# A change to a kernel

A Trainium2 kernel in raw Bass. Each change is traced through the code before it is run; then its result is given, and at the end why.

## The kernel

This version passes the check below. Parts that the changes do not touch are left out, as marked.

~~~python
from contextlib import ExitStack
import numpy as np
import concourse.bass as bass
from concourse import mybir
ALU = mybir.AluOpType
ACT = mybir.ActivationFunctionType
AX = mybir.AxisListType
F32 = mybir.dt.float32
F32R = mybir.dt.float32r
BF16 = mybir.dt.bfloat16
I32 = mybir.dt.int32
U32 = mybir.dt.uint32
P = 128
EPS = 1e-5
HEADS = 8
DH = 64
SCALE = 1.0 / (DH ** 0.5 * float(np.log(20)))
def spread_blocks(sp, blocks, rows, landed):
    for a in range(4):
        sp.dma_start(blocks[a * 32:(a + 1) * 32], rows[:, bass.ts(a, P)]).then_inc(landed, 16)
def turn_blocks(nc, turned, blocks):
    return nc.vector.transpose(turned.rearrange("p c (i q) -> p q c i", q=4),
                               blocks.rearrange("p q (i c) -> p q c i", c=turned.shape[1]))
def part_sum(part):
    return 32 if part == 2 else 16
def load_part(sp, weights, part, w, landed):
    f = weights["f"][part]
    if part < 2:
        sp.dma_start(f[:, :, :], w.rearrange("(p c) h -> p c h", p=P)).then_inc(landed, 16)
        return
    m = f.shape[1] - 1
    H = w.shape[0]
    sp.dma_start(f[:, 0:m, :], w[0:m * P].rearrange("(m p) n -> p m n", p=P)).then_inc(landed, 16)
    sp.dma_start(f[0:H - m * P, m, :], w[m * P:H]).then_inc(landed, 16)
def split_high(nc, weights, part, p, made):
    f, hi = weights["f"][part], weights["hi"][p][part]
    if part < 2:
        nc.scalar.activation(hi[:, :, :], f[:, :, :], ACT.Copy).then_inc(made, 1)
        return
    m, r = f.shape[1] - 1, weights["last_rows"]
    nc.scalar.activation(hi[:, 0:m, :], f[:, 0:m, :], ACT.Copy).then_inc(made, 1)
    nc.scalar.activation(hi[0:r, m, :], f[0:r, m, :], ACT.Copy).then_inc(made, 1)
def split_low(nc, weights, part, p, made):
    f, hi, lo = weights["f"][part], weights["hi"][p][part], weights["lo"][p][part]
    if part < 2:
        nc.vector.tensor_tensor(lo[:, :, :], f[:, :, :], hi[:, :, :].bitcast(F32), ALU.subtract).then_inc(made, 1)
        return
    m, r = f.shape[1] - 1, weights["last_rows"]
    nc.vector.tensor_tensor(lo[:, 0:m, :], f[:, 0:m, :], hi[:, 0:m, :].bitcast(F32), ALU.subtract).then_inc(made, 1)
    nc.vector.tensor_tensor(lo[0:r, m, :], f[0:r, m, :], hi[0:r, m, :].bitcast(F32), ALU.subtract).then_inc(made, 1)
def attention_block(nc, ctx, dims, dram, keep):
    B, C, L = dims["B"], dims["C"], dims["L"]
    NH = B * HEADS
    NT = B * C // P
    KC = L // P
    def sb(name, shape, dt=F32):
        return ctx.enter_context(nc.sbuf_tensor(name, shape, dt))
    def sem(name):
        return ctx.enter_context(nc.semaphore(name))
# ... lines 60 to 62 left out
    E, H = dims["E"], dims["H"]
# ... lines 64 to 99 left out
    ps_max = ctx.enter_context(nc.psum_tensor("ps_max", [P, 2, L], F32))
    ps_s = ctx.enter_context(nc.psum_tensor("ps_s", [P, KC, L], F32))
    ps_o = [ctx.enter_context(nc.psum_tensor(f"ps_o{p}", [P, L], F32)) for p in range(2)]
# ... lines 103 to 161 left out
    def within(i, p, ahead=0):
        return not isinstance(i, int) or 0 <= 2 * i + p + ahead < NH
    block = ctx.enter_context(nc.Block("attention"))
    @block.sync
    def _(sp):
        def load(i, b):
            for p in range(2):
                if not isinstance(i, int) or i >= 1:
                    heads = 2 * i + (p - 1)
                    if not isinstance(i, int):
# ... lines 172 to 178 left out
                for half in head_rows:
                    sp.dma_start(kd[p][half, :], c_rows[2 * i + p]).then_inc(k_landed[p], 16)
            if not isinstance(i, int) or i >= 2:
                pairs = i - 1 if isinstance(i, int) else sp.snap(i - 1)
                sp.wait_ge(v_made, pairs)
# ... lines 184 to 186 left out
        def store(t, b, rows):
# ... lines 188 to 191 left out
            if not isinstance(t, int):
                sp.sem_inc(sp_passed, 1)
            if not isinstance(t, int) or t >= 2:
                sp.wait_ge(blocks_turned, turned)
            if not isinstance(t, int):
                sp.sem_inc(sp_passed, 1)
            spread_blocks(sp, x_blocks[b], x_hat[rows], blocks_landed if rows < 2 else last_landed)
            sp.dma_start(xn_rows[bass.ts(t, P), :], x_hat[rows][:, :]).then_inc(xhat_stored, 16)
        def load_x1(tiles):
            rows = dram["x"].rearrange("b (t p) l -> p (b t) l", p=P)
            sp.dma_start(x1[:, tiles, :], rows[:, tiles]).then_inc(x1_landed, 16)
# ... lines 203 to 227 left out
    def _(pool):
# ... lines 229 to 234 left out
        def inverse_sigma(made, count, mean_var, out):
            nc.gpsimd.tensor_scalar(var_e[:, :], mean_var[:, 1:2], EPS, None, ALU.add).then_inc(rstd_step, 1)
            pool.wait_ge(rstd_step, count * 2 + 1)
            nc.gpsimd.tensor_tensor(out[:, 0:1], var_e[:, :], minus_half[:, :], ALU.pow).then_inc(rstd_step, 1)
            pool.wait_ge(rstd_step, count * 2 + 2)
            pool.sem_inc(pool_passed, 1)
            nc.gpsimd.tensor_scalar(out[:, 1:2], mean_var[:, 0:1], out[:, 0:1], -1.0, ALU.mult,
                                    ALU.mult).then_inc(made, 1)
# ... lines 243 to 261 left out
        def add_attention(i):
            pool.wait_ge(attn_made, i + 1)
            nc.gpsimd.tensor_tensor(x1[:, i, :], x1[:, i, :], attn[:, :], ALU.add).then_inc(x1_made, 1)
            pool.wait_ge(x1_made, i + 1)
            pool.sem_inc(pool_passed, 1)
        def tile_sigma(t, calls):
            if not isinstance(t, int) or t >= 1:
                pool.wait_ge(xhat_made, t)
            pool.wait_ge(stats2_made, t + 1)
            pool.sem_inc(pool_passed, 1)
            inverse_sigma(rstd2_made, calls, mv2, rstd2)
        for n in range(3):
            queries(n // 2, n % 2, n)
        def pair(i, calls):
            later = within(i, 0, 3)
            if later:
                queries(i + 1, 1, calls)
            if isinstance(i, int) and i == 1:
                pool.wait_ge(x1_landed, 32)
            if not isinstance(i, int) or i >= 1:
                add_attention(i - 1)
            if within(i, 0, 4):
                queries(i + 2, 0, calls + 1)
            if not isinstance(i, int) or i >= 1:
                tile_sigma(i - 1, calls + 2 if within(i, 0, 4) else calls + 1 if later else calls)
        pair(0, 3)
# ... lines 288 to 296 left out
    def _(act):
        def highs(i, p):
            act.wait_ge(k_landed[p], 32 * (i + 1))
            if not isinstance(i, int) or i >= 1:
                act.wait_ge(s_ready, 2 * (2 * i + p - 1))
            nc.scalar.activation(k_hl[p][:, :], kd[p][:, :], ACT.Copy).then_inc(khi_made, 1)
            act.wait_ge(rstd_made, 2 * i + p + 1)
            act.wait_ge(x_landed[p], 32 * (i + 1))
            nc.scalar.activation(q_hi[p][:, :], xd[p][:, :], ACT.Identity, scale=rstd[p][:, 0:1],
                                 bias=rstd[p][:, 1:2]).then_inc(qhi_made, 1)
            nc.scalar.activation(k_h1[p][0:DH, :], kd[p][0:DH, :], ACT.Copy).then_inc(kh1_made, 1)
        def max_row(i, p):
            act.wait_ge(row_ready, 2 * i + p + 1)
            nc.scalar.activation(q_lo[p][DH:DH + 1, :], ps_max[DH:DH + 1, 0, :], ACT.Copy).then_inc(row_made, 1)
        def exponents(i, p):
            if not isinstance(i, int) or i >= 1:
                act.wait_ge(pv_done, 2 * i + p - 1)
            for half in range(2):
                c = slice(half * KC // 2, (half + 1) * KC // 2)
                act.wait_ge(s_ready, 2 * (2 * i + p) + half + 1)
                act.sem_inc(act_passed, 1)
                nc.scalar.activation(probs[p][:, c, :], ps_s[:, c, :], ACT.Exp,
                                     scale=s_pair[:, bass.ts(i, 1)]).then_inc(exp_done, 1)
        def numerators(i, p):
            act.wait_ge(pv_done, 2 * i + p + 1)
            if not isinstance(i, int) or i >= 1:
                act.wait_ge(attn_made, i)
            rows = head_rows[p]
            nc.scalar.activation(numer[rows, :], ps_o[p][rows, :], ACT.Copy).then_inc(numer_made, 1)
        def tile_norm(t, b):
            act.wait_ge(rstd2_made, t + 1)
            if not isinstance(t, int) or t >= 1 and b < 2:
                act.wait_ge(xhat_stored, 16 * t)
                act.wait_ge(blocks_landed, 64 * t)
            nc.scalar.activation(x_hat[b][:, :], x1[:, bass.ts(t, 1), :].rearrange("p o l -> p (o l)"), ACT.Identity,
                                 scale=rstd2[:, 0:1], bias=rstd2[:, 1:2]).then_inc(xhat_made, 1)
        def tile_copy(t):
            act.wait_ge(blocks_turned, t + 1)
            nc.scalar.activation(xt[:, :, bass.ts(t, P)], x_turned[:, :, :], ACT.Copy).then_inc(xt_made, 1)
        def step(i, p, b):
            if within(i, p, -1):
                numerators(*((i - 1, 1) if p == 0 else (i, 0)))
            if within(i, p, 1):
                exponents(*((i, 1) if p == 0 else (i + 1, 0)))
            if within(i, p, 3):
                highs(*((i + 1, 1) if p == 0 else (i + 2, 0)))
            if within(i, p, 2):
                max_row(i + 1, p)
            if p == 0 and within(i, p, -4):
                tile_norm(i - 2, b)
            if p and within(i, p, -7):
                tile_copy(i - 3)
        def weights_high(part):
            act.wait_ge(w_landed[part], part_sum(part))
            split_high(nc, weights, part, 0, whi_made)
# ... lines 352 to 357 left out
        nc.scalar.activation(gate_t[:, :, :], ps_o[1][:, 0:KC * E].rearrange("p (c e) -> p c e", c=KC),
                             ACT.Copy).then_inc(gate_made, 1)
        max_row(0, 0)
        act.wait_ge(scale_made, 1)
# ... lines 362 to 380 left out
        def logits(q):
            act.wait_ge(logits_ready, q + 1)
            nc.scalar.activation(logits_t[:, bass.ts(q, L)], ps_max[0:E, q % 2, :], ACT.Copy).then_inc(logits_made, 1)
        logits(0)
        tile_copy(NT - 3)
# ... lines 386 to 391 left out
    def _(dve):
# ... lines 393 to 408 left out
        def head_stats(i, p):
            dve.wait_ge(x_landed[p], 32 * (i + 1))
            nc.vector.bn_stats(stats[p][:, :], xd[p][:, :]).then_inc(stats_raw, 1)
            if not isinstance(i, int) or i >= 1:
                dve.wait_ge(rstd_made, 2 * i + p - 1)
            dve.wait_ge(stats_raw, 2 * i + p + 1)
            dve.sem_inc(dve_passed, 1)
            nc.vector.bn_aggr(mv[p][:, :], stats[p][:, :]).then_inc(stats_made, 1)
        def values(i, b, turns):
            dve.wait_ge(rows_landed[b], 64 * (turns + 1))
            if not isinstance(i, int) or i >= 2:
                dve.wait_ge(pv_done, 2 * i - 2)
            for p in range(2):
                last = nc.vector.transpose(v_t[b][:, :, 2 * p, :].rearrange("p c (g j) -> p g c j", g=2),
                                           k_rows[b][:, 2 * p:2 * p + 2, :].rearrange("p g (j c) -> p g c j", c=KC))
            last.then_inc(v_made, 1)
        def take_max(i, p, half):
            dve.wait_ge(max_ready, 2 * (2 * i + p) + half + 1)
            nc.vector.tensor_reduce(qmax[p][:, 2 * half:2 * half + 2], ps_max[:, :, :], AX.X,
                                    ALU.max).then_inc(max_taken, 1)
        def spread_max(i, p):
            dve.wait_ge(max_taken, 2 * (2 * i + p) + 2)
            if not isinstance(i, int) or i >= 1 or p:
                dve.wait_ge(row_ready, 2 * i + p)
            nc.vector.tensor_tensor(diag[:, :, :], neg_ident[:, :].unsqueeze(1).to_broadcast([P, KC, P]),
                                    qmax[p][:, :].unsqueeze(2).to_broadcast([P, KC, P]),
                                    ALU.mult).then_inc(diag_made, 1)
        def turn_sums(i, p):
            dve.wait_ge(pv_done, 2 * i + p + 1)
            if not isinstance(i, int) or i >= 1:
                dve.wait_ge(recip_made, 2 * i - 1)
            nc.vector.transpose(sums_t[head_rows[p], :], ps_o[p][head_rows[1 - p], :]).then_inc(sums_turned, 1)
        def normalize(i):
            dve.wait_ge(sums_turned, 2 * i + 2)
            nc.vector.reciprocal(recip_col[:, :],
                                 sums_t[:, :].rearrange("p (b c) -> p b c", c=32)[:, :, 0]).then_inc(recip_made, 1)
            dve.wait_ge(recip_made, 2 * i + 1)
            nc.vector.transpose(recip[:, :],
                                recip_col[:, :].unsqueeze(2).to_broadcast([P, L // 32, 32])).then_inc(recip_made, 1)
            dve.wait_ge(recip_made, 2 * i + 2)
            dve.wait_ge(numer_made, 2 * i + 2)
            if not isinstance(i, int) or i >= 1:
                dve.wait_ge(x1_made, i)
            nc.vector.tensor_tensor(attn[:, :], numer[:, :], recip[:, :], ALU.mult).then_inc(attn_made, 1)
        def tile_stats(t):
            dve.wait_ge(x1_made, t + 1)
            if not isinstance(t, int) or t >= 1:
                dve.wait_ge(rstd2_made, t)
            nc.vector.bn_stats(stats2[:, :], x1[:, t, :]).then_inc(stats2_raw, 1)
            dve.wait_ge(stats2_raw, t + 1)
            dve.sem_inc(dve_passed, 1)
            nc.vector.bn_aggr(mv2[:, :], stats2[:, :]).then_inc(stats2_made, 1)
        def tile_turn(t, b):
            if isinstance(t, int) and t == NT - 1:
                dve.wait_ge(last_landed, 64)
            else:
                dve.wait_ge(blocks_landed, 64 * (t + 1))
            if not isinstance(t, int) or t >= 1:
                dve.wait_ge(xt_made, t)
            turn_blocks(nc, x_turned[:, :, :], x_blocks[b]).then_inc(blocks_turned, 1)
# ... lines 469 to 484 left out
        def step(i, p, b, turns):
            if within(i, p, -1):
                turn_sums(*((i - 1, 1) if p == 0 else (i, 0)))
            if within(i, p, 2):
                take_max(i + 1, p, 0)
            if within(i, p, 3):
                head_stats(*((i + 1, 1) if p == 0 else (i + 2, 0)))
            if within(i, p, 2):
                take_max(i + 1, p, 1)
                spread_max(i + 1, p)
            if p == 0 and within(i, p, -1):
                normalize(i - 1)
            if p and within(i, p, -2):
                tile_stats(i - 1)
            if p and within(i, p, -7):
                tile_turn(i - 3, 1 - b)
            if p and within(i, p, 1):
                values(i + 1, 1 - b, turns + b)
        for i in range(4):
# ... lines 504 to 509 left out
        def weights_low(part):
            dve.wait_ge(whi_made, part + 1)
            split_low(nc, weights, part, 0, wlo_made)
# ... lines 513 to 519 left out
        weights_low(1)
        tile_turn(NT - 3, 1)
        tile_stats(NT - 1)
        tile_turn(NT - 2, 0)
        dve.wait_ge(whi_made, 4)
        weights_low(2)
        tile_turn(NT - 1, 1)
    @block.tensor
    def _(pe):
        def max_scores(i, p, half):
            pe.wait_ge(klo_made, 2 * i + p + 1)
            pe.wait_ge(qhi_made, 2 * i + p + 1)
            if half or p or not isinstance(i, int) or i >= 1:
                pe.wait_ge(max_taken, 2 * (2 * i + p) + half)
            if half == 0 and (p or not isinstance(i, int) or i >= 1):
                pe.wait_ge(row_made, 2 * i + p)
            for j in range(2):
                last = nc.tensor.matmul(ps_max[:, j, :], q_hi[p][:, bass.ts(2 * half + j, P)], k_hl[p][:, :],
                                        start=True, stop=True)
            last.then_inc(max_ready, 1)
        def spread_row(i, p):
            pe.wait_ge(diag_made, 2 * i + p + 1)
            nc.tensor.matmul(ps_max[:, 0, :], ones_r[:, :], diag[:, :, :], start=True,
                             stop=True).then_inc(row_ready, 1)
        def chunk_keys(k, c, rows):
            return k[0:rows, c:L:KC]
        def scores_high(i, p):
            if p or not isinstance(i, int) or i >= 1:
                pe.wait_ge(exp_done, 2 * (2 * i + p))
            for c in range(KC):
                nc.tensor.matmul(ps_s[:, c, :], chunk_keys(k_hl[p], c, P), q_hi[p][:, :], start=True, stop=False)
        def scores_low(i, p):
            pe.wait_ge(row_made, 2 * i + p + 1)
            pe.wait_ge(kh1_made, 2 * i + p + 1)
            pe.wait_ge(qlo_made, 2 * i + p + 1)
            for c in range(KC):
                last = nc.tensor.matmul(ps_s[:, c, :], chunk_keys(k_h1[p], c, 96), q_lo[p][0:96, :],
                                        start=False, stop=True)
                if c % 2:
                    last.then_inc(s_ready, 1)
        def weigh_values(i, p, b, chunks):
            for c in chunks:
                if c == 0:
                    pe.wait_ge(v_made, i + 1)
                    if not isinstance(i, int) or i >= 1:
                        pe.wait_ge(numer_made, 2 * i + p - 1)
                        pe.wait_ge(sums_turned, 2 * i + p - 1)
                    elif p:
                        pe.wait_ge(gate_made, 1)
                if c % 2 == 0:
                    pe.wait_ge(exp_done, 2 * (2 * i + p) + c // 2 + 1)
                last = nc.tensor.matmul(ps_o[p][:, :], v_t[b][:, c, p:p + 2, :], probs[p][:, c, :], start=c == 0,
                                        stop=c == KC - 1)
            if KC - 1 in chunks:
                last.then_inc(pv_done, 1)
        def step(i, p, b, turns):
            following = (i, 1) if p == 0 else (i + 1, 0)
            if within(i, p, 1):
                scores_high(*following)
            if within(i, p, 2):
                max_scores(i + 1, p, 0)
            if within(i, p, 1):
                scores_low(*following)
            weigh_values(i, p, b, [0])
            if within(i, p, 2):
                max_scores(i + 1, p, 1)
            weigh_values(i, p, b, [1, 2, 3])
            if within(i, p, 2):
                spread_row(i + 1, p)
        pe.wait_ge(ident_made, 1)
        pe.wait_ge(consts_made, 7)
        max_scores(0, 0, 0)
        pe.wait_ge(gate_landed, 16)
        for c in range(KC):
            last = nc.tensor.transpose(ps_o[1][:, c * E:(c + 1) * E], gate_sb[:, c:L:KC], ident[0:E, 0:E])
        last.then_inc(gate_turned, 1)
        max_scores(0, 0, 1)
        spread_row(0, 0)
        scores_high(0, 0)
        max_scores(0, 1, 0)
        scores_low(0, 0)
        max_scores(0, 1, 1)
        spread_row(0, 1)
        for i in range(4):
            step(i, 0, i % 2, i // 2)
            step(i, 1, i % 2, i // 2)
        with pe.Fori(0, (NT - 6) // 2) as k:
            for b in range(2):
                step(k * 2 + (4 + b), 0, b, k + 2)
                step(k * 2 + (4 + b), 1, b, k + 2)
        for i in range(NT - 2, NT):
            step(i, 0, i % 2, i // 2)
            step(i, 1, i % 2, i // 2)
        pe.wait_ge(row_made, NH)
        for q in range(dims["early_logits"]):
            pe.wait_ge(xt_made, (q + 1) * (L // P))
            if q >= 2:
                pe.wait_ge(logits_made, q - 1)
            for c in range(KC):
                last = nc.tensor.matmul(ps_max[0:E, q % 2, :], gate_t[:, c, :], xt[:, c, bass.ts(q, L)], start=c == 0,
                                        stop=c == KC - 1)
            last.then_inc(logits_ready, 1)
def experts_block(nc, ctx, dims, dram, keep):
    T, L, E, H = dims["T"], dims["L"], dims["E"], dims["H"]
    NT = T // P
    GROUP = 2 * P
    NS = T // GROUP
    NX = 2 * T // GROUP + E - 1
    KC = L // P
    MH = -(-H // P)
    HR = [min(P, H - m * P) for m in range(MH)]
    assert NS == 8 and NX % 2 == 1 and KC == 4 and MH == 3 and E == 8
    def sb(name, shape, dt=F32):
        return ctx.enter_context(nc.sbuf_tensor(name, shape, dt))
    def ps(name, shape, dt=F32):
        return ctx.enter_context(nc.psum_tensor(name, shape, dt))
    def sem(name):
        return ctx.enter_context(nc.semaphore(name))
    x1, xt, ident, ones_f = keep["x1"], keep["xt"], keep["ident"], keep["ones_f"]
    gate_t, logits_t, x_rows, weights = keep["gate_t"], keep["logits_t"], keep["x_rows"], keep["weights"]
    for half in ("hi", "lo"):
        weights[half].append([sb(f"w{n}_{half}1", [P, c, f], F32R)
                              for n, c, f in ((1, KC, H), (3, KC, H), (2, MH, L))])
    w_hi, w_lo = weights["hi"], weights["lo"]
    x_hi = [sb(f"x_hi{b}", [P, KC, GROUP], F32R) for b in range(2)]
    x_lo = [sb(f"x_lo{b}", [P, KC, GROUP], F32R) for b in range(2)]
    silu = sb("silu", [P, MH, GROUP])
    g_f = sb("g_f", [P, MH, GROUP])
    g_hi = sb("g_hi", [P, MH, GROUP], F32R)
    g_lo = sb("g_lo", [P, MH, GROUP], F32R)
    y_sb = [sb(f"y_sb{j}", [P, L]) for j in range(2)]
    x_blocks = [xt[:, b, 0:2 * L].rearrange("p (j q f) -> p j q f", j=2, q=4) for b in range(2)]
    x_turned = [xt[:, 2 + b, 0:KC * GROUP].rearrange("p (c t) -> p c t", c=KC) for b in range(2)]
    slots_in = [sb(f"slots_in{p}", [P, 2, 2], U32) for p in range(2)]
    slots_out = [sb(f"slots_out{p}", [P, 2, 2], U32) for p in range(2)]
    e_neg = sb("e_neg", [P, NT, E])
    score = sb("score", [P, NT, E])
    top = sb("top", [P, NT, 8])
    top_i = sb("top_i", [P, NT, 8], U32)
    top_f = sb("top_f", [P, NT, 2])
    iota_e = sb("iota_e", [P, E])
    chosen = [sb(f"chosen{j}", [P, NT, E]) for j in range(2)]
    either = sb("either", [P, NT, E], BF16)
    top_sum = sb("top_sum", [P, NT])
    top_inv = sb("top_inv", [P, NT])
    upper = sb("upper", [P, P], BF16)
    ones_b = sb("ones_b", [P, P], BF16)
    running = sb("running", [P, E, NT])
    before = sb("before", [P, E])
    count = sb("count", [P, E])
    need = sb("need", [P, E])
    need_up = sb("need_up", [P, E])
    ends = sb("ends", [P, E])
    starts = sb("starts", [P, E])
    place_a = sb("place_a", [P, E, NT])
    picked = sb("picked", [P, NT, E])
    dest_f = sb("dest_f", [P, 2, NT])
    dest = sb("dest", [P, 2, NT], U32)
    entry = sb("entry", [P, NT, 2, 2], U32)
    iota_g = sb("iota_g", [1, NX + 1])
    past = sb("past", [1, NX + 1, E])
    group_f = sb("group_f", [1, NX + 1])
    group_e = sb("group_e", [1, NX + 1], I32)
    table = sb("table", [P, 2 * NX, 2], U32)
    ps_h = [ps(f"ps_h{m}", [P, 2, GROUP]) for m in range(MH)]
    ps_y = [ps(f"ps_y{j}", [P, L]) for j in range(2)]
    ps_r = ps("ps_r", [P, 4, P])
    names = """logits_ready logits_made logits_turned exp_made score_step
        top_made entry_iota iota_made either_made ranks_ready route_step dest_made group_made consts_set upper_zero
        upper_made table_preset table_filled table_landed xhi_made xlo_made hu_ready silu_made gf_made ghi_made
        glo_made y_ready y_taken out_stored upper_hi_made upper_lo_made lower_hi_made lower_lo_made ins_made outs_made
        turned add_done w1_landed w3_landed w2_landed entry_made gather_passed sp_passed""".split()
    S = {n: sem(n) for n in names}
    x_landed = [sem(f"rows_landed{p}") for p in range(2)]
    blocks_landed = [sem(f"blocks_landed{p}") for p in range(2)]
    w_landed = [S["w1_landed"], S["w3_landed"], S["w2_landed"]]
    out, xn, slot_table = dram["out"], dram["xn"], dram["slots"]
    block = ctx.enter_context(nc.Block("experts"))
    LAST = NS + NX - 1
    def at_least(v, bound):
        return not isinstance(v, int) or v >= bound
    def at_most(v, bound):
        return not isinstance(v, int) or v <= bound
    def run(eng, step, between=None):
        for G in range(2):
            step(G, G)
            if between is not None and G == 0:
                between()
        with eng.Fori(1, (NS - 2) // 2) as k:
            for b in range(2):
                step(k * 2 + b, b)
        for G in range(NS - 2, NS + 2):
            step(G, G % 2, G - NS, (G - NS) // 2)
        with eng.Fori(1, (NX - 3) // 2) as k:
            for b in range(2):
                step(k * 2 + (NS + b), b, k * 2 + b, k)
        for G in range(LAST - 2, LAST + 1):
            step(G, G % 2, G - NS, (G - NS) // 2)
    @block.sync
    def _(sp):
        def load(k, w, parts):
            for part in parts:
                if k is not None and at_least(k, 2):
                    if part < 2:
                        sp.wait_ge(S["upper_lo_made"], 2 * k - 3 + part)
                    else:
                        sp.wait_ge(S["lower_lo_made"], 2 * k - 2)
                load_part(sp, weights, part, w[part], w_landed[part])
        def load_group(s, parts):
            e = sp.value_load(group_e[0:1, bass.ds(s, 1)], min_val=0, max_val=E - 1)
            load(s + 1, [dram["w1"][e], dram["w3"][e], dram["w2"][e]], parts)
        def store(t):
            sp.wait_ge(S["y_taken"], t + 1)
            sp.dma_start(out[bass.ts(t, P), :], x1[:, t, :]).then_inc(S["out_stored"], 16)
        def spread(s, h, p):
            sp.wait_ge(x_landed[p], 32 * (h + 1))
            if at_least(s, 2):
                sp.wait_ge(S["turned"], 2 * (s - 1))
            else:
                sp.wait_ge(S["xlo_made"], 2 * NS)
            if not isinstance(s, int):
                sp.sem_inc(S["sp_passed"], 1)
            for j in range(2):
                spread_blocks(sp, x_blocks[p][:, j], x_rows[:, 2 * p + j, :], blocks_landed[p])
        with sp.Fori(0, NS - 2) as t:
            store(t)
        sp.wait_ge(S["group_made"], 1)
        load_group(0, (0, 1, 2))
        for t in range(NS - 2, 2 * NS - 4):
            store(t)
        spread(0, 0, 0)
        spread(1, 0, 1)
        load_group(1, (0, 1))
        for t in range(2 * NS - 4, 2 * NS - 2):
            store(t)
        load_group(2, (0, 1))
        spread(2, 1, 0)
        for t in range(2 * NS - 2, 2 * NS):
            store(t)
        load_group(1, (2,))
        with sp.Fori(0, (NX - 3) // 2) as k:
            for u in range(2):
                s = k * 2 + (3 + u)
                load_group(s, (0, 1))
                spread(s, k + (1 + u), 1 - u)
                load_group(k * 2 + (2 + u), (2,))
        load_group(NX - 1, (2,))
    @block.gpsimd
    def _(pool):
        nc.gpsimd.memset(upper[:, :], 1.0).then_inc(S["upper_zero"], 1)
        pool.wait_ge(S["upper_zero"], 1)
        nc.gpsimd.affine_select(out=upper[:, :], in_=upper[:, :], compare_op=ALU.is_gt, fill=0.0, base=0,
                                pattern=[[1, P]], channel_multiplier=-1).then_inc(S["upper_made"], 1)
        nc.gpsimd.iota(iota_e[:, :], [[1, E]], base=0, channel_multiplier=0,
                       allow_small_or_imprecise_dtypes=True).then_inc(S["iota_made"], 1)
        nc.gpsimd.iota(iota_g[:, :], [[1, NX + 1]], base=0, channel_multiplier=0,
                       allow_small_or_imprecise_dtypes=True).then_inc(S["iota_made"], 1)
        nc.gpsimd.iota(entry[:, :, :, 0], [[P, NT], [0, 2]], base=0, channel_multiplier=1).then_inc(S["entry_iota"], 1)
        nc.gpsimd.iota(table[:, :, 0], [[0, 2 * NX]], base=T, channel_multiplier=1).then_inc(S["entry_iota"], 1)
        nc.gpsimd.iota(table[:, :, 1], [[0, 2 * NX]], base=0, channel_multiplier=0).then_inc(S["entry_iota"], 1)
        pool.wait_ge(S["entry_iota"], 3)
        table_dram = slot_table.rearrange("(g p) w -> p g w", p=P)
        pool.dma_start(table_dram, table[:, :, :]).then_inc(S["table_preset"], 16)
        pool.wait_ge(S["table_preset"], 16)
        pool.wait_ge(S["dest_made"], 1)
        pool.wait_ge(S["entry_made"], 1)
        for i in range(NT):
            for j in range(2):
                nc.gpsimd.indirect_dma_start(
                    slot_table, bass.IndirectOffsetOnAxis(ap=dest[:, j, i:i + 1], axis=0), entry[:, i, j, :],
                    None).then_inc(S["table_filled"], 16)
        pool.wait_ge(S["table_filled"], 16 * 2 * NT)
        pool.dma_start(table[:, :, :], table_dram).then_inc(S["table_landed"], 16)
        pool.wait_ge(S["table_landed"], 16)
        def slots_for(s, slots, made):
            if not isinstance(s, int):
                pool.sem_inc(S["gather_passed"], 1)
            nc.gpsimd.tensor_copy(slots[:, :, :], table[:, bass.ts(s, 2), :]).then_inc(made, 1)
        def fetch(s, h, p):
            if at_least(s, 2):
                pool.wait_ge(blocks_landed[p], 128 * h)
            slots_for(s, slots_in[p], S["ins_made"])
            pool.wait_ge(S["ins_made"], s + 1)
            pool.sem_inc(S["gather_passed"], 1)
            for j in range(2):
                nc.gpsimd.indirect_dma_start(
                    x_rows[:, 2 * p + j, :], None, xn,
                    bass.IndirectOffsetOnAxis(ap=slots_in[p][:, j, 0:1], axis=0)).then_inc(x_landed[p], 16)
        def add(s, p):
            for j in range(2):
                pool.wait_ge(S["y_taken"], 2 * (NS + s) + j + 1)
                if j or at_least(s, 1):
                    pool.wait_ge(S["add_done"], 16 * (2 * s + j))
                pool.sem_inc(S["gather_passed"], 1)
                nc.gpsimd.indirect_dma_start(
                    out, bass.IndirectOffsetOnAxis(ap=slots_out[p][:, j, 0:1], axis=0), y_sb[j][:, :], None,
                    compute_op=ALU.add).then_inc(S["add_done"], 16)
        def step(s, p, h):
            add(s, p)
            if at_most(s, NX - 5):
                fetch(s + 4, h + 2, p)
            if at_most(s, NX - 3):
                pool.wait_ge(S["add_done"], 32 * (s + 1))
                slots_for(s + 2, slots_out[p], S["outs_made"])
        for s in range(2):
            fetch(s, 0, s)
            slots_for(s, slots_out[s], S["outs_made"])
        for s in range(2):
            fetch(s + 2, 1, s)
        pool.wait_ge(S["out_stored"], 16 * 2 * NS)
        for s in range(2):
            step(s, s, 0)
        with pool.Fori(1, (NX - 5) // 2) as k:
            for p in range(2):
                step(k * 2 + p, p, k)
        for s in range(NX - 5, NX):
            step(s, s % 2, s // 2)
        pool.wait_ge(S["add_done"], 32 * NX)
    @block.scalar
    def _(act):
        def split_x(G, b, j, s=None):
            if at_least(G, 2):
                act.wait_ge(S["hu_ready"], 3 * (G - 1))
            if s is None:
                source = xt[:, :, bass.ds(G * GROUP + j * P, P)]
            else:
                act.wait_ge(S["turned"], 2 * s + j + 1)
                source = x_turned[b][:, :, bass.ts(j, P)]
            nc.scalar.activation(x_hi[b][:, :, bass.ts(j, P)], source, ACT.Copy).then_inc(S["xhi_made"], 1)
        def gate(G, m):
            act.wait_ge(S["hu_ready"], 3 * G + m + 1)
            if at_least(G, 1):
                act.wait_ge(S["gf_made"], 3 * G + m - 2)
            nc.scalar.activation(silu[0:HR[m], m, :], ps_h[m][0:HR[m], 0, :], ACT.Silu).then_inc(S["silu_made"], 1)
        def weight_y(G, s, p):
            for j in range(2):
                act.wait_ge(S["y_ready"], 2 * G + j + 1)
                act.wait_ge(S["outs_made"], s + 1)
                if at_least(s, 1):
                    act.wait_ge(S["add_done"], 16 * (2 * s - 1 + j))
                nc.scalar.activation(y_sb[j][:, :], ps_y[j][:, :], ACT.Copy,
                                     scale=slots_out[p][:, j, 1:2].bitcast(F32)).then_inc(S["y_taken"], 1)
        def upper_high(k, p, part):
            act.wait_ge(S["hu_ready"], 3 * (k + (NS - 2)))
            act.wait_ge(w_landed[part], 16 * k)
            split_high(nc, weights, part, p, S["upper_hi_made"])
        def lower_high(k, p):
            act.wait_ge(S["y_ready"], 2 * (k + (NS - 2)))
            act.wait_ge(w_landed[2], 32 * k)
            split_high(nc, weights, 2, p, S["lower_hi_made"])
        for G in range(2):
            for j in range(2):
                split_x(G, G, j)
        for n, q in enumerate(range(dims["early_logits"], T // L)):
            act.wait_ge(S["logits_ready"], n + 1)
            nc.scalar.activation(logits_t[:, bass.ts(q, L)], ps_y[n % 2][0:E, :], ACT.Copy).then_inc(S["logits_made"], 1)
        act.wait_ge(S["logits_turned"], 1)
        nc.scalar.activation(e_neg[:, :, :], ps_r[:, 0, :].rearrange("p (i e) -> p i e", e=E), ACT.Exp,
                             scale=-1.0).then_inc(S["exp_made"], 1)
        for m in range(MH):
            gate(0, m)
        def step(G, b, s=None, h=None):
            routed_2 = s is not None and at_least(s, -2) and at_most(s, NX - 3)
            if routed_2:
                upper_high(s + 3, 1 - b, 0)
                upper_high(s + 3, 1 - b, 1)
            if at_most(G, LAST - 1):
                gate(G + 1, 0)
            if s is not None and at_least(s, 0):
                weight_y(G, s, b)
            if s is None:
                for j in range(2):
                    split_x(G + 2, b, j)
            elif routed_2:
                for j in range(2):
                    split_x(G + 2, b, j, s + 2)
            if s is not None and at_least(s, -1) and at_most(s, NX - 2):
                lower_high(s + 2, b)
            if at_most(G, LAST - 1):
                gate(G + 1, 1)
                gate(G + 1, 2)
        run(act, step)
    @block.vector
    def _(dve):
        def split_x(G, b, j, s=None):
            dve.wait_ge(S["xhi_made"], 2 * G + j + 1)
            source = xt[:, :, bass.ds(G * GROUP + j * P, P)] if s is None else x_turned[b][:, :, bass.ts(j, P)]
            nc.vector.tensor_tensor(x_lo[b][:, :, bass.ts(j, P)], source, x_hi[b][:, :, bass.ts(j, P)].bitcast(F32),
                                    ALU.subtract).then_inc(S["xlo_made"], 1)
        def turn(s, h, p):
            dve.wait_ge(blocks_landed[p], 128 * (h + 1))
            for j in range(2):
                turn_blocks(nc, x_turned[p][:, :, bass.ts(j, P)], x_blocks[p][:, j]).then_inc(S["turned"], 1)
        def hidden(G, m):
            r = HR[m]
            dve.wait_ge(S["silu_made"], 3 * G + m + 1)
            nc.vector.tensor_tensor(g_f[0:r, m, :], silu[0:r, m, :], ps_h[m][0:r, 1, :],
                                    ALU.mult).then_inc(S["gf_made"], 1)
            dve.wait_ge(S["gf_made"], 3 * G + m + 1)
            if at_least(G, 1):
                dve.wait_ge(S["y_ready"], 2 * G)
            nc.vector.tensor_copy(g_hi[0:r, m, :], g_f[0:r, m, :]).then_inc(S["ghi_made"], 1)
            dve.wait_ge(S["ghi_made"], 3 * G + m + 1)
            nc.vector.tensor_tensor(g_lo[0:r, m, :], g_f[0:r, m, :], g_hi[0:r, m, :].bitcast(F32),
                                    ALU.subtract).then_inc(S["glo_made"], 1)
        def add_x1(G):
            for j in range(2):
                dve.wait_ge(S["y_ready"], 2 * G + j + 1)
                t = G * 2 + j
                nc.vector.tensor_tensor(x1[:, t, :], ps_y[j][:, :], x1[:, t, :], ALU.add).then_inc(S["y_taken"], 1)
        def upper_low(k, p, part):
            dve.wait_ge(S["upper_hi_made"], 2 * k - 1 + part)
            split_low(nc, weights, part, p, S["upper_lo_made"])
        def lower_low(k, p):
            dve.wait_ge(S["lower_hi_made"], 2 * k)
            split_low(nc, weights, 2, p, S["lower_lo_made"])
        def scores():
            dve.wait_ge(S["exp_made"], 1)
            nc.vector.tensor_scalar(e_neg[:, :, :], e_neg[:, :, :], 1.0, None, ALU.add).then_inc(S["score_step"], 1)
            dve.wait_ge(S["score_step"], 1)
            nc.vector.reciprocal(score[:, :, :], e_neg[:, :, :]).then_inc(S["score_step"], 1)
            dve.wait_ge(S["score_step"], 2)
            for i in range(NT):
                nc.vector.max(top[:, i, :], score[:, i, :]).then_inc(S["top_made"], 1)
            for i in range(NT):
                dve.wait_ge(S["top_made"], i + 1)
                last = nc.vector.max_index(top_i[:, i, :], top[:, i, :], score[:, i, :])
            last.then_inc(S["score_step"], 1)
            dve.wait_ge(S["score_step"], 3)
            nc.vector.tensor_copy(top_f[:, :, :], top_i[:, :, 0:2]).then_inc(S["score_step"], 1)
            dve.wait_ge(S["score_step"], 4)
            dve.wait_ge(S["iota_made"], 2)
            for j in range(2):
                nc.vector.tensor_tensor(chosen[j][:, :, :], iota_e[:, :].unsqueeze(1).to_broadcast([P, NT, E]),
                                        top_f[:, :, j:j + 1].to_broadcast([P, NT, E]),
                                        ALU.is_equal).then_inc(S["score_step"], 1)
            dve.wait_ge(S["score_step"], 6)
            nc.vector.tensor_tensor(either[:, :, :], chosen[0][:, :, :], chosen[1][:, :, :],
                                    ALU.add).then_inc(S["either_made"], 1)
            nc.vector.tensor_tensor(top_sum[:, :], top[:, :, 0], top[:, :, 1], ALU.add).then_inc(S["score_step"], 1)
            dve.wait_ge(S["score_step"], 7)
            nc.vector.tensor_scalar(top_sum[:, :], top_sum[:, :], 1e-20, None, ALU.add).then_inc(S["score_step"], 1)
            dve.wait_ge(S["score_step"], 8)
            nc.vector.reciprocal(top_inv[:, :], top_sum[:, :]).then_inc(S["score_step"], 1)
            dve.wait_ge(S["score_step"], 9)
            for j in range(2):
                nc.vector.scalar_tensor_tensor(entry[:, :, j, 1].bitcast(F32), top[:, :, j], dims["routed_scale"],
                                               top_inv[:, :], ALU.mult, ALU.mult).then_inc(S["score_step"], 1)
            dve.wait_ge(S["score_step"], 11)
            dve.wait_ge(S["entry_iota"], 3)
            dve.sem_inc(S["entry_made"], 1)
        def places():
            ranks = ps_r[:, 1, :].rearrange("p (e i) -> p e i", e=E)
            totals = ps_r[:, 2, :]
            steps = [0]
            def routed(ins):
                steps[0] += 1
                ins.then_inc(S["route_step"], 1)
                dve.wait_ge(S["route_step"], steps[0])
            dve.wait_ge(S["ranks_ready"], 1)
            routed(nc.vector.tensor_tensor_scan(running[:, :, :].rearrange("p e i -> p (e i)"), ones_f[:, 0:E * NT], totals,
                                                0.0, ALU.mult, ALU.add))
            routed(nc.vector.memset(before[:, 0:1], 0.0))
            routed(nc.vector.tensor_copy(before[:, 1:E], running[:, 0:E - 1, NT - 1]))
            routed(nc.vector.tensor_tensor(count[:, :], running[:, :, NT - 1], before[:, :], ALU.subtract))
            routed(nc.vector.tensor_scalar(need[:, :], count[:, :], 1.0 / GROUP, 0.5 - 0.5 / GROUP, ALU.mult, ALU.add))
            routed(nc.vector.tensor_scalar(need_up[:, :], need[:, :], 8388608.0, None, ALU.add))
            routed(nc.vector.tensor_scalar(need[:, :], need_up[:, :], -8388608.0, None, ALU.add))
            routed(nc.vector.tensor_tensor_scan(ends[:, :], ones_f[:, 0:E], need[:, :], 0.0, ALU.mult, ALU.add))
            routed(nc.vector.tensor_tensor(past[:, :, :], ends[0:1, :].unsqueeze(1).to_broadcast([1, NX + 1, E]),
                                           iota_g[:, :].unsqueeze(2).to_broadcast([1, NX + 1, E]), ALU.is_le))
# ... lines 991 to 1005 left out
        def step(G, b, s=None, h=None):
            routed_2 = s is not None and at_least(s, -2) and at_most(s, NX - 3)
            if routed_2:
                upper_low(s + 3, 1 - b, 0)
                upper_low(s + 3, 1 - b, 1)
            if routed_2:
                turn(s + 2, h + 1, b)
            if s is None or not at_least(s, 0):
                add_x1(G)
            if at_most(G, LAST - 1):
                hidden(G + 1, 0)
            if s is None:
                for j in range(2):
                    split_x(G + 2, b, j)
            elif routed_2:
                for j in range(2):
                    split_x(G + 2, b, j, s + 2)
            if s is not None and at_least(s, -1) and at_most(s, NX - 2):
                lower_low(s + 2, b)
            if at_most(G, LAST - 1):
                hidden(G + 1, 1)
                hidden(G + 1, 2)
# ... lines 1028 to 1036 left out
    def _(pe):
        def up(G, b, tiles, k, p):
# ... lines 1039 to 1041 left out
            for m in tiles:
                cols = slice(m * P, m * P + HR[m])
                if at_least(G, 1):
                    pe.wait_ge(S["gf_made"], 3 * G + m - 2)
                for part in range(2):
# ... lines 1047 to 1053 left out
        def down(G, k, p):
# ... lines 1055 to 1057 left out
            for j in range(2):
                if at_least(G, 1):
                    pe.wait_ge(S["y_taken"], 2 * G + j - 1)
                for m in range(MH):
                    pe.wait_ge(S["glo_made"], 3 * G + m + 1)
                    r, tokens = HR[m], bass.ts(j, P)
                    nc.tensor.matmul(ps_y[j][:, :], g_hi[0:r, m, tokens], hi[0:r, m, :], start=m == 0, stop=False)
                    nc.tensor.matmul(ps_y[j][:, :], g_hi[0:r, m, tokens], lo[0:r, m, :], start=False, stop=False)
                    last = nc.tensor.matmul(ps_y[j][:, :], g_lo[0:r, m, tokens], hi[0:r, m, :], start=False,
                                            stop=m == MH - 1)
                last.then_inc(S["y_ready"], 1)
        late = T // L - dims["early_logits"]
        for n, q in enumerate(range(dims["early_logits"], T // L)):
            for c in range(KC):
                last = nc.tensor.matmul(ps_y[n % 2][0:E, :], gate_t[:, c, :], xt[:, c, bass.ts(q, L)], start=c == 0,
                                        stop=c == KC - 1)
            last.then_inc(S["logits_ready"], 1)
        pe.wait_ge(S["logits_made"], late)
        for i in range(NT):
            last = nc.tensor.transpose(ps_r[:, 0, i * E:(i + 1) * E], logits_t[:, bass.ts(i, P)], ident[0:E, 0:E])
        last.then_inc(S["logits_turned"], 1)
        up(0, 0, range(MH), None, 0)
        def count_ranks():
            pe.wait_ge(S["either_made"], 1)
            pe.wait_ge(S["upper_made"], 1)
            pe.wait_ge(S["consts_set"], 1)
            by_expert = either[:, :, :].rearrange("p i e -> p e i")
            nc.tensor.matmul(ps_r[:, 1, :], upper[:, :], by_expert, start=True, stop=True)
            nc.tensor.matmul(ps_r[:, 2, :], ones_b[:, :], by_expert, start=True, stop=True).then_inc(S["ranks_ready"], 1)
        def step(G, b, s=None, h=None):
            routed, routed_1 = s is not None and at_least(s, 0), s is not None and at_least(s, -1)
            set_1 = (s + 2, b) if routed_1 else (None, 0)
            if at_most(G, LAST - 1):
                up(G + 1, 1 - b, [0], *set_1)
            if isinstance(G, int) and G == 0:
                count_ranks()
            down(G, *((s + 1, 1 - b) if routed else (None, 0)))
            if at_most(G, LAST - 1):
                up(G + 1, 1 - b, [1, 2], *set_1)
        run(pe, step)
def build(nc, ins, out):
    x = ins["x"]
    B, C, L = x.shape
    E, _, H = ins["L0_ffn_w1"].shape
    T = B * C
    NT = T // P
    NX = 2 * T // (2 * P) + E - 1
    dims = {"B": B, "C": C, "L": L, "T": T, "E": E, "H": H, "routed_scale": 2.5, "early_logits": 3}
    dram = {
# ... lines 1107 to 1109 left out
        "xn": nc.dram_tensor("xn", (T + P, L), F32, kind="Internal").ap(),
        "slots": nc.dram_tensor("slots", (NX * 2 * P, 2), U32, kind="Internal").ap(),
    }
    with ExitStack() as common:
        def sb(name, shape, dt=F32):
            return common.enter_context(nc.sbuf_tensor(name, shape, dt))
# ... lines 1116 to 1120 left out
        KC, MH = L // P, -(-H // P)
# ... lines 1122 to 1128 left out
_INS = ['x', 'ctx_2048', 'itok_B_779_1933', 'L0_ffn_gate_w', 'L0_ffn_w1', 'L0_ffn_w2', 'L0_ffn_w3', 'L0_ffn_sw1',
        'L0_ffn_sw2', 'L0_ffn_sw3']
def kernel(**inputs):
# ... lines 1132 to 1135 left out
    for name in _INS:
        a = np.ascontiguousarray(inputs[name])
        arrays[f"in_{name}_dram"] = a
        aps[name] = nc.dram_tensor(f"in_{name}_dram", a.shape, mybir.dt.from_np(a.dtype), kind="ExternalInput").ap()
    shape = inputs["x"].shape
    rows = shape[0] * shape[1]
    out = nc.dram_tensor("out_0_dram", (rows + P, shape[2]), F32, kind="ExternalOutput").ap()
# ... lines 1143 to 1146 left out
~~~

## The check

Each version is built for the chip and then run in the instruction-level simulator with its race detector on. The run must end, and the outputs must be finite and agree with the reference within bounds. A version can fail by a data race, a semaphore race, a deadlock, NaN or inf, wrong values, a read of memory that it has not written, or a refusal by the build. The simulator fills memory that was never written with NaN and refuses most reads of bytes that still belong to an earlier tile.

## Change 1, to the kernel above

~~~diff
--- before.py
+++ after.py
@@ -647,7 +647,7 @@
     g_f = sb("g_f", [P, MH, GROUP])
     g_hi = sb("g_hi", [P, MH, GROUP], F32R)
     g_lo = sb("g_lo", [P, MH, GROUP], F32R)
-    y_sb = [sb(f"y_sb{j}", [P, L]) for j in range(2)]
+    y_sb = [[sb(f"y_sb{p}{j}", [P, L]) for j in range(2)] for p in range(2)]
     x_blocks = [xt[:, b, 0:2 * L].rearrange("p (j q f) -> p j q f", j=2, q=4) for b in range(2)]
     x_turned = [xt[:, 2 + b, 0:KC * GROUP].rearrange("p (c t) -> p c t", c=KC) for b in range(2)]
     slots_in = [sb(f"slots_in{p}", [P, 2, 2], U32) for p in range(2)]
@@ -808,11 +808,11 @@
         def add(s, p):
             for j in range(2):
                 pool.wait_ge(S["y_taken"], 2 * (NS + s) + j + 1)
-                if j or at_least(s, 1):
-                    pool.wait_ge(S["add_done"], 16 * (2 * s + j))
+                if j == 0 and at_least(s, 1):
+                    pool.wait_ge(S["add_done"], 32 * s)
                 pool.sem_inc(S["gather_passed"], 1)
                 nc.gpsimd.indirect_dma_start(
-                    out, bass.IndirectOffsetOnAxis(ap=slots_out[p][:, j, 0:1], axis=0), y_sb[j][:, :], None,
+                    out, bass.IndirectOffsetOnAxis(ap=slots_out[p][:, j, 0:1], axis=0), y_sb[p][j][:, :], None,
                     compute_op=ALU.add).then_inc(S["add_done"], 16)
         def step(s, p, h):
             add(s, p)
@@ -855,9 +855,9 @@
             for j in range(2):
                 act.wait_ge(S["y_ready"], 2 * G + j + 1)
                 act.wait_ge(S["outs_made"], s + 1)
-                if at_least(s, 1):
-                    act.wait_ge(S["add_done"], 16 * (2 * s - 1 + j))
-                nc.scalar.activation(y_sb[j][:, :], ps_y[j][:, :], ACT.Copy,
+                if at_least(s, 2):
+                    act.wait_ge(S["add_done"], 32 * (s - 1))
+                nc.scalar.activation(y_sb[p][j][:, :], ps_y[j][:, :], ACT.Copy,
                                      scale=slots_out[p][:, j, 1:2].bitcast(F32)).then_inc(S["y_taken"], 1)
         def upper_high(k, p, part):
             act.wait_ge(S["hu_ready"], 3 * (k + (NS - 2)))
~~~

### Trace

1. Hunks in order.
   - Hunk 1: `y_sb` goes from two `[P, L]` SBUF tiles to four, indexed `[p][j]`.
   - Hunk 2, Pool `add`: the `add_done` wait before j = 1 is removed. The wait before j = 0 becomes `32 * s` for s ≥ 1, and the source becomes `y_sb[p][j]`.
   - Hunk 3, Activation `weight_y`: the wait becomes `32 * (s - 1)` from s = 2, and the destination becomes `y_sb[p][j]`.

2. Sizes. The assertions give KC = 4, so L = 512. NS = 8 and GROUP = 256 give T = 2048 and NT = 16. With E = 8, NX = 4096 / 256 + 7 = 23. Two more `[P, 512]` F32 tiles cost 4096 bytes per partition.

3. Does the space still suffice? H is not printed, and neither are the shapes of the `keep` tiles (`build` is partly left out). MH = 3 only puts H between 257 and 384. Each weight set takes 32·H + 6144 bytes, and there may be five of them. `logits_t` and `x_rows` may or may not share bytes. The total cannot be formed; the growth is not negligible, so refusal stays a minor open risk.

4. Do reader and writer agree on the name `y_sb[p][j]`? The writer is called as `weight_y(G, s, b)`. In `run`, the fixed routed trips use G % 2 with s = G - 8, so b = s % 2; the loop uses s = k*2 + b. Pool uses `step(s, s, 0)` for s = 0, 1, then `step(k * 2 + p, p, k)`, then `step(s, s % 2, s // 2)`. Both sides choose parity s % 2. The add waits `y_taken >= 2 * (NS + s) + j + 1`. For s = 0 that is 17 for j = 0 and 18 for j = 1: `add_x1` contributes 16 increments over G = 0..7, then `weight_y` adds one per j. Every byte read was written first.

5. Can Activation overwrite `y_sb[p]` while an add still reads it? At s = 2 the set is 0, last read by the adds of s = 0. The wait is `add_done >= 32`. At s = 22 it is `>= 672`, covering the adds of s = 0..20. s = 0 and s = 1 write fresh sets and need no such wait. The buffer reuse is sound provided the count cannot be reached by other adds, which the next step tests.

6. Can different increments meet an `add_done` wait? Pool's j = 0 add at step s issues after `add_done >= 32 * s`. Both adds of s = 0 must finish to give 32 before either add of s = 1 is issued. So the value 32·(s - 1) awaited by Activation can only come from the complete adds through s - 2. Within a step the two adds interleave between 32·s and 32·(s + 1), but no wait uses a value strictly inside that span: `slots_for(s + 2, ...)` waits `32 * (s + 1)`, and the last wait is `32 * NX` = 736. No ambiguous wait remains.

7. Deadlock? For s = 2, Activation needs 32, produced by adds that need `y_taken` 17 and 18, both made at s = 0. For s = 22 it needs 672, from adds through s = 20, with `y_taken` counts made by then. `outs_made >= s + 1` is produced by Pool after step s - 2. No cycle appears.

8. Are the slots stable? `slots_out[p]` is refilled for s + 2 only after both adds of s complete. Activation's read of it as `scale` for j precedes the matching `y_taken`, on which each add waits. That access closes.

9. Now the removed j = 1 wait. The old line at s = 0, j = 1 waited for 16, so only one accumulating scatter was outstanding. Now j = 0 is issued, Pool waits only for `y_taken` 18, and j = 1 is issued. `y_taken` 18 comes from Activation reading `ps_y[1]`; nothing in its wait at s = 0 or 1 concerns the j = 0 add. The two scatters into `out` can be in flight together. Same queue does not help: the Trainium skill, on DMA, says two DMAs through the same engine are not ordered, and that an accumulate reads its destination and writes it later, so another accumulate landing in between is lost.

10. Do the two scatters name the same rows? For real tokens one expert's group holds distinct tokens, because a token picks an expert at most once (`top` 1 and 2 are different indices). Padding is different. The table is preset by `iota(table[:, :, 0], [[0, 2 * NX]], base=T, channel_multiplier=1)`: every column g holds T + p at partition p. So an unfilled slot in column 2s and an unfilled slot in column 2s + 1 at the same partition both name row T + p. `out` has `rows + P` rows, so these are legal, real bytes.

11. Is such a group certain? The slots number 23 × 256 = 5888 and 4096 are filled, leaving 1792 padding slots. `places` is partly left out, but `need` rounds count / 256 upward and `ends` accumulates it, so experts occupy whole groups in turn. To avoid overlap, each expert's last group may carry at most 128 padding slots, and no group may be wholly empty. Eight experts then account for at most 1024. The other 768 slots must be three empty groups, which overlap on all 128 rows. Overlap therefore occurs on every routing.

12. Would it show as values instead? The table's second word is preset to 0, so padding adds carry scale 0, and rows T onwards are beyond the token rows. A lost update there leaves token rows correct. What remains is the unordered read-modify-write of the same DRAM bytes.

13. Comparison with other unordered scatters: the 32 fills of `slot_table` also run without waits, but fill distinct places, so their passing does not clear overlapping accumulates.

14. Weighing. Names, parity, reuse and semaphore counts hold. The fault is the pair of accumulating scatters within one step, overlapping on padding rows T..T+127 with certainty in at least one group. The forecast is a DRAM data race. The space total and the detector's view of same-queue accumulates leave some doubt.

Verdict before the run: it fails with a data race (chance of passing: 23 in 100).

### Result

The version failed with a data race.

~~~text
RaceCondition: Single-core race (core 0)
READ(out_0_dram) without proper synchronization with prior op WRITE(out_0_dram) that updates add_done to 144, but this READ only waited on add_done >= 128. Both are SDMA packets (numbered per (queue, engine) ring, over the whole run, in the order their producers registered them): prior is packet #58 on SWDGE queue 0 (qPoolDynamic) engine 8; current is packet #59 on SWDGE queue 0 (qPoolDynamic) engine 8: same ring (engine 8), but no packet from #58 up to (not including) #59 carries DMB, and a bit on the later packet itself orders nothing before it. Remedy: DMB on the earlier packet (or one betw [cut]
Prior Instruction I-2959 :  PL DMACopy out=[dt.float32@out_0_dram_set:[[512, 2176], [1, 512]]] in=[dt.float32@y_sb00_set:[[512, 128], [1, 512]], dt.uint32@slots_out0_set:[[4, 128], [1, 1]], R[Pool_last_index_2957]] queue=qPoolDynamic mode=Copy oob_is_err=True cce_op=AluOpType.add single_packet=False ant_dge_precooked=False  update:S[add_done]+=16
Current Instruction I-2966 :  PL DMACopy out=[dt.float32@out_0_dram_set:[[512, 2176], [1, 512]]] in=[dt.float32@y_sb01_set:[[512, 128], [1, 512]], dt.uint32@slots_out0_set+2:[[4, 128], [1, 1]], R[Pool_last_index_2964]] queue=qPoolDynamic mode=Copy oob_is_err=True cce_op=AluOpType.add single_packet=False ant_dge_precooked=False  update:S[add_done]+=16
~~~

## Trying a fix

Steps 9 to 11 found it. At s = 4, `add_done` 144 is 32 * 4 + 16, due from the j = 0 add (`y_sb00`); the j = 1 add (`y_sb01`) waited only for 128. The message's remedy is cut. The j = 1 wait must return; widening `out` touches omitted lines.

~~~diff
--- before.py
+++ after.py
@@ -809,6 +809,6 @@
             for j in range(2):
                 pool.wait_ge(S["y_taken"], 2 * (NS + s) + j + 1)
-                if j == 0 and at_least(s, 1):
-                    pool.wait_ge(S["add_done"], 32 * s)
+                if j or at_least(s, 1):
+                    pool.wait_ge(S["add_done"], 16 * (2 * s + j))
                 pool.sem_inc(S["gather_passed"], 1)
                 nc.gpsimd.indirect_dma_start(
~~~

Every accumulate now waits for the full count of the one before it, so two are never in flight on the same padding rows. The four `y_sb` tiles and Activation's wait of `32 * (s - 1)` stay; that count comes only from adds through s - 2. The failing version was built and run, so space suffices. A fault later than s = 4 could still have been hidden, but counts, parity and slot reuse give no sign of one. Chance of passing: 95 in 100.

The patched version passed the check.

The run confirms that the restored wait closes the race in the simulator; the patched version was not run on a chip. The patch cures the fault, giving up the overlap of one step's two scatters; the four tiles and Activation's later wait stay. That "widening `out` touches omitted lines" is a guess: the declaration with `rows + P`, the `iota` that names the padding rows and the declaration of `xn`, which the same row numbers index, are all printed; what the left-out lines would need is not shown.

## Why change 1 failed

The deciding rule stands in the message, and the Trainium skill's page on DMA agrees: sharing a ring does not order a later accumulate's read behind an earlier one's write. Before the change, `16 * (2 * s + j)` held each scatter until its predecessor's full count.

On a chip the hazard is real, but padding weight is preset to 0, so a lost add there would change no token row. Whether any harm shows is not run.

The trace in hindsight. The forecast was right, by the right cause. Steps 9 and 10 decided it, and they hold. Step 11 rests on the left-out part of `places`. The result settles the doubt of step 14 about same-queue accumulates, and the doubt of step 3: the version was built and ran to s = 4, and the patched version keeps the four tiles. Step 13's distinction is likely right, since the unwaited fills of `slot_table` raised no report. That the colliding rows are padding stays likely, not shown.

To carry over. When a change such as double buffering removes a wait between an accumulating DMA and another access, check separately whether that wait also ordered their accesses to the same destination bytes, even on one queue; padding slots that share rows are enough to collide.
